# A change to a kernel

A Trainium2 kernel in raw Bass. Each change is traced through the code before it is run; then its result is given, and at the end why.

## The inputs

From the reference program:

~~~python
kernel_name = 'mk_cond_resid_d4_seqx_r4_1e3813'
~~~

The reference program's inputs, by name, type and shape:

~~~text
x: float32 [16, 256, 256]
cond_1024: float32 [16, 256]
L0_cond_Wx: float32 [256, 256]
L0_cond_Wh: float32 [256, 256]
L0_cond_b: float32 [256]
L1_cond_Wx: float32 [256, 1024]
L1_cond_Wh: float32 [256, 1024]
L1_cond_b: float32 [1024]
L2_cond_gate_w: float32 [768, 4]
L2_cond_gate_b: float32 [4]
L2_cond_time_w: float32 [256, 8]
L2_cond_time_b: float32 [8]
L2_cond_ew1: float32 [4, 256, 1024]
L2_cond_eb1: float32 [4, 1024]
L2_cond_ew2: float32 [4, 1024, 256]
L2_cond_eb2: float32 [4, 256]
L2_cond_sw1: float32 [256, 1024]
L2_cond_sb1: float32 [1024]
L2_cond_sw2: float32 [1024, 256]
L2_cond_sb2: float32 [256]
L3_cond_base_up: float32 [256, 256]
L3_cond_base_down: float32 [256, 256]
L3_cond_ln_gamma: float32 [256]
L3_cond_ln_beta: float32 [256]
L3_cond_W1: float32 [256, 256]
L3_cond_bias1: float32 [256]
L3_cond_W2: float32 [256, 8192]
L3_cond_bias2: float32 [8192]
~~~

## The kernel

This version passes the check below. Parts that the changes do not touch are left out, as marked.

~~~python
from contextlib import ExitStack
import concourse.bass as bass
import numpy as np
from concourse import mybir
F32 = mybir.dt.float32
F16 = mybir.dt.float16
I32 = mybir.dt.int32
ALU = mybir.AluOpType
ACT = mybir.ActivationFunctionType
AX_X = mybir.AxisListType.X
P = 128
B, T, D = 16, 256, 256
C = D // P
U = 16
NB = T // U
G = 8
H = 4
E = 4
SHARED = E
F = 1024
M = F // P
# ... lines 22 to 35 left out
def build_program(nc, a, out, scratch):
    ctx = ExitStack()
    with ctx:
# ... lines 39 to 44 left out
        WE = sb("WE", [P, 2 * (E + 1), 2, C * F], F16)
# ... lines 46 to 50 left out
        stage = [sb(f"stage{i}", [P, 2048], F32) for i in range(2)]
# ... lines 52 to 69 left out
        to = sb("to", [P, C * B], F32)
# ... lines 71 to 77 left out
        blocksum = sb("blocksum", [P, C * B, NB], F32)
# ... lines 79 to 99 left out
        cond = sb("cond", [B, D], F32)
        sq, ln = gel[0:B, 0, :], gel[0:B, 1, :]
        st = sb("st", [B, 4], F32)
        lnwb = GH[0:B].rearrange("b i h n -> b (i h n)").bitcast(F32)
        gamma, beta = lnwb[:, 0:D], lnwb[:, D:2 * D]
        lnT = sb("lnT", [P, C, B], F32)
        bias1 = sb("bias1", [P, C], F32)
        hidT = sb("hidT", [P, C, 2, B], F32)
        low_f = sb("low_f", [P, LOW_N], F32)
        low_bias = sb("low_bias", [P, LOW_N], F32)
        rows = sb("rows", [P, 2, Q * C, R, LOW_D], F16)
        bank = [ctx.enter_context(nc.psum_tensor(f"bank{i}", [P, 512], F32)) for i in range(8)]
        FIG, OB = bank[0:2], bank[2:4]
        RB, HB, YB = bank[4], bank[5:7], bank[7]
        low_bank = HB[0][:, 256:256 + LOW_N]
        x_bank = [bank[0:4], [*bank[5:8], bank[1]]]
        mid_bank = [bank[0:2], bank[6:8]]
        place = [0]
        def late(*shape):
            n = int(np.prod(shape))
            place[0] += n
            flat = seq[:, 2 * (place[0] - n):2 * place[0]].bitcast(F32)
            names = ["i", "j", "k", "l"][:len(shape)]
            return flat.rearrange(f"p ({' '.join(names)}) -> p {' '.join(names)}", **dict(zip(names, shape)))
        lg, pr, rank, w_be = [late(E, B) for _ in range(4)]
        g1, g2 = late(B), late(B)
        before = late(E, E, B)
        oh, oh_s = late(2, E, B), late(2, E, B)
        wmask = late(E, 3, B)
        wprod = late(2, E, 3, B)
        wslot = late(2, 3, B)
        tmp_bm, b1sel = late(2, B, M), late(2, B, M)
        tmp_y = late(C, 3 * B)
        ybias = late(C, 3, B)
        idx_f = late(2, B)
        xhl_flat = XHL[:].rearrange("p h c b t -> p (h c b t)")
        xin = xhl_flat.bitcast(F32).rearrange("p (s b d) -> p s b d", s=2, b=B)
        w2_in = stage[1].rearrange("p (c n) -> p c n", c=C)
        dead = stage[0]
        down, up, upT = [dead[:, i * C * D:(i + 1) * C * D].rearrange("p (c n) -> p c n", c=C) for i in range(3)]
        low = [stage[1][0:K3, 512 * i:512 * (i + 1)].bitcast(F16) for i in range(4)]
        adead = WE[:].rearrange("p j h n -> p (j h n)")
        X3 = seq[:, 2 * place[0]:2 * place[0] + 4096].rearrange("p (s h c t) -> p s h c t", s=4, h=2, c=C)
        MH = adead[:, 6144:8192].rearrange("p (s h c t) -> p s h c t", s=2, h=2, c=C)
        fdead = adead[:, 8192:16384].bitcast(F32)
        weff_f = fdead[:, 0:2048].rearrange("p (s q c n) -> p s q c n", s=2, q=2, c=C)
        beside = 2 * place[0] + 4096
        assert beside + 3072 <= 12288
        weff_home = {(0, 0): seq[:, beside:beside + 1024], (1, 0): seq[:, beside + 1024:beside + 2048],
                     (0, 1): seq[:, beside + 2048:beside + 3072], (1, 1): adead[:, 0:1024]}
        weff = {at: home.rearrange("p (h c n) -> p h c n", h=2, c=C) for at, home in weff_home.items()}
        early_f = dead[:, 3 * C * D:4 * C * D].rearrange("p (c n) -> p c n", c=C)
        EARLY = ((0, 0), (0, 1), (1, 0))
# ... lines 153 to 159 stand in the diff
            pe_cond v_cond a_cond v_gate pe_gate a_gate v_xr v_x2p v_sum
            a_xr p_xr pe_rx pe_r a_rh  p_rlo p_x1 p_x1h p_x1l
            ld_gate_bias p_gate_bias a_fig_seed a_o_seed pe_fig pe_o a_fig v_ig v_c2 a_tc v_hh v_h2 v_hl v_x2
            pe_h a_g v_gh v_gl pe_d v_y
            pe_mod v_seg v_oh v_wm v_idx v_ln a_ln v_own p_b1 p_bias pe_w2 v_low a_low v_lowlo ld_bias2
            pe_ad v_ad v_x3 pe_e0 pe_e1 v_e0 v_e1 a_e0 a_e1 v_w0 v_w1 a_x3 p_x3
            pe_id pe_mid a_mid v_mid pe_out a_out""".split()
        s = {n: sem(n) for n in names}
        block = ctx.enter_context(nc.Block())
        PIECE = 256
        N_RNN, N_LSTM, N_MATRIX = 1, 16, 8
        LSTM_SPLIT = N_RNN + N_LSTM
        SHARED_SPLIT = LSTM_SPLIT + 2 * N_MATRIX
        ALL_SPLIT = SHARED_SPLIT + 2 * E * N_MATRIX
        def rnn_piece():
            flat = lambda t: t.rearrange("p w c n -> p (w c n)")
            return flat(rnn_raw), S_RNN, flat(RW[:, HI]), flat(RW[:, LO])
        def lstm_piece(i):
            w, c, gate = i // 8, i // 4 % 2, i % 4
            scale = (S_LSTM, S_LSTM / 2)[w] * (2 if gate == 3 else 1)
            at = slice(gate * D, (gate + 1) * D)
            return (stage[w][:, (i % 8) * PIECE:(i % 8 + 1) * PIECE], scale, LW[:, HI, w, c, at], LW[:, LO, w, c, at])
        def shared_piece(i):
            w, at = i // N_MATRIX, slice(i % N_MATRIX * PIECE, (i % N_MATRIX + 1) * PIECE)
            j = 2 * SHARED + w
            return stage[w][:, at], (S_W1, S_W2)[w], WE[:, j, HI, at], WE[:, j, LO, at]
        def expert_piece(j, i):
            at = slice(i * PIECE, (i + 1) * PIECE)
            part_ = lambda h: WE[:, bass.ds(j, 1), h, at].rearrange("p o n -> p (o n)")
            return stage[0][:, at], S_W1, part_(HI), part_(LO)
        EXPERT_WINDOWS = (2, 4, 5, 6, 7, 9, 11, 12)
        def x_tiles(half, i):
            return X[:, i % C, 4 * (i // C):4 * (i // C) + 4, half * P:(half + 1) * P]
        def in_slot(b, slot):
            return b * 8 + (16 - 8 * slot)
        def in_quarter(b, r):
            return b * 4 + (16 - 4 * r)
        cols = lambda name, k: a[name].rearrange("(m p) -> p m", p=P)
        def small_tables(engine):
            small = [(sb1[:, :], cols("L2_cond_sb1", M)), (sb2[:, :], cols("L2_cond_sb2", C)),
                     (gate_w[:, :, :], a["L2_cond_gate_w"].rearrange("(f p) e -> p f e", p=P)),
                     (time_w[:, :, :], a["L2_cond_time_w"].rearrange("(c p) e -> p c e", p=P)),
                     (gate_b[:, :], a["L2_cond_gate_b"].rearrange("(e o) -> e o", o=1)),
                     (time_b[:, :], a["L2_cond_time_b"].rearrange("(k e) -> e k", k=2)),
                     ]
            small += [(eb1[:, e, :], a["L2_cond_eb1"][e].rearrange("(m p) -> p m", p=P)) for e in range(E)]
            small += [(eb2[:, e, :], a["L2_cond_eb2"][e].rearrange("(m p) -> p m", p=P)) for e in range(E)]
            assert len(small) == N_SMALL
            for dst, src in small:
                engine.dma_start(dst, src).then_inc(s["ld_small"], 16)
        def adapter_steps(engine, step):
            first, turns = 3, 2
            for b in range(first):
                step(b, b, b > 0, True, True, True)
            for i in range(turns):
                for k in range(4):
                    step(i * 4 + (first + k), (first + k) % 4, True, True, True, True)
            for b in range(first + 4 * turns, B + 1):
                step(b, b % 4, True, b < B, b + 1 < B, b + 2 < B)
        @block.sync
        def _(sp):
            with nc.allow_non_contiguous_dma(reason="small tables, once"):
                sp.dma_start(cond[:, :], a["cond_1024"]).then_inc(s["ld_cond"], 16)
                wide = lambda w: w.rearrange("(c p) n -> p c n", p=P)
                def load_x(half, quarter):
                    some = slice(4 * quarter, 4 * quarter + 4)
                    sp.dma_start(xin[:, half, some, :], a["x"][some, half * P:(half + 1) * P, :].rearrange("b t d -> t b d")
                                 ).then_inc(s[f"ld_x{half * 4 + quarter}"], 16)
                for quarter in range(4):
                    load_x(0, quarter)
                for w, name in enumerate(("L0_cond_Wx", "L0_cond_Wh")):
                    sp.dma_start(rnn_raw[:, w], wide(a[name])).then_inc(s["ld_rnn"], 16)
                sp.wait_ge(s["g_const"], 3)
                for row in (0, 32):
                    sp.dma_start(bias_rows[row:row + 1, 0:4 * D],
                                 a["L1_cond_b"].rearrange("(a n) -> a n", a=1)).then_inc(s["ld_bias"], 16)
                    sp.dma_start(bias_rows[row:row + 1, 4 * D:5 * D],
                                 a["L0_cond_b"].rearrange("(a n) -> a n", a=1)).then_inc(s["ld_bias"], 16)
                for w, name in enumerate(("L1_cond_Wx", "L1_cond_Wh")):
                    sp.dma_start(stage[w][:, :].rearrange("p (c n) -> p c n", c=C), wide(a[name])
                                 ).then_inc(s[f"ld_stage{w}"], 16)
                for quarter in range(4):
                    load_x(1, quarter)
                for i, tile in enumerate(FIG_TILES + O_TILES):
                    sp.dma_start(gate_bias[:, i:i + 1], a["L1_cond_b"][tile * P:(tile + 1) * P].rearrange("(p o) -> p o", o=1)
                                 ).then_inc(s["ld_gate_bias"], 16)
                small_tables(sp)
                sp.wait_ge(s["v_wlo"], N_RNN + N_LSTM // 2)
                sp.dma_start(stage[0][:, :].rearrange("p (c n) -> p c n", c=C), wide(a["L2_cond_sw1"])
                             ).then_inc(s["ld_stage0"], 16)
# ... lines 250 to 276 stand in the diff
                sp.wait_ge(s["a_low"], Q * C)
                sp.wait_ge(s["v_lowlo"], Q * C)
                for g in range(Q * C):
                    for place, h in enumerate((HI, LO, HI) if g // C in LEFT else (HI, HI, LO)):
                        for t in range(4):
                            at = g % C * P + t * LOW_D
                            dst = scratch[place, :, g // C, at:at + LOW_D].rearrange("(b r) d -> b r d", r=R)
                            sp.dma_start(dst, rows[32 * t:32 * t + B, h, g]).then_inc(s["st_scratch"], 16)
                sp.wait_ge(s["st_scratch"], N_SCRATCH)
            def load_low(b, r):
                sp.dma_start(low[r], scratch[:, bass.ds(b * R, R), :, :].rearrange("h r q d -> h r (q d)")
                             ).then_inc(s[f"ld_low{r}"], 16)
            def store_out(b, slot):
                sp.wait_ge(s["a_out"], b * 2 + 2)
                sp.dma_start(out[bass.ds(b, 1), :, :].rearrange("o (k p) d -> p (o k) d", p=P),
                             y4[:, slot]).then_inc(s[f"st_out{slot}"], 16)
            def step(b, r, prev, this, next1, next2):
                if not isinstance(b, int) or b + 4 < B:
                    sp.wait_ge(s["pe_e1"], b + 1)
                    load_low(b + 4, r)
                if prev:
                    store_out(b - 1, (r + 1) % 2)
            for b in range(4):
                load_low(b, b)
            adapter_steps(sp, step)
            for slot in range(2):
                sp.wait_ge(s[f"st_out{slot}"], 16 * (B // 2))
        @block.gpsimd
        def _(pool):
            nc.gpsimd.memset(idf[:], 0.0).then_inc(s["g_const"], 1)
            nc.gpsimd.memset(id64[:], 0.0).then_inc(s["g_const"], 1)
            nc.gpsimd.memset(bias_rows[:], 0.0).then_inc(s["g_const"], 1)
            pool.wait_ge(s["g_const"], 3)
            for ident, one in ((idf, 1.0), (id64, S_AD)):
                nc.gpsimd.affine_select(out=ident[:], in_=ident[:], compare_op=ALU.not_equal, fill=one,
                                        base=0, pattern=[[-1, P]], channel_multiplier=1
                                        ).then_inc(s["g_const"], 1)
            def rnn_step(blk, r):
                n = blk * U + r
                slot = r % 2
                x = X[:, :, :, bass.ds(blk * U + r, 1)].rearrange("p c b o -> p (c b o)")
                h = rf[:, slot].rearrange("p c b -> p (c b)")
                x1 = x1s[:, slot].rearrange("p c b -> p (c b)")
                pool.wait_ge(s["a_rh"], n + 1)
                nc.gpsimd.tensor_tensor(RH[:, slot, LO], rf[:, slot], RH[:, slot, HI], ALU.subtract
                                        ).then_inc(s["p_rlo"], 1)
                nc.gpsimd.tensor_tensor(x1, x, h, ALU.add).then_inc(s["p_x1"], 1)
                xs = XS[:, (r // G) % 2]
                nc.gpsimd.tensor_tensor(xs[:, HI, :, r % G, :],
                                        X[:, :, :, bass.ds(blk * U + r, 1)].rearrange("p c b o -> p c (b o)"),
                                        rf[:, slot], ALU.add).then_inc(s["p_x1h"], 1)
                pool.wait_ge(s["p_x1"], 2 * n + 1)
                pool.wait_ge(s["p_x1h"], n + 1)
                nc.gpsimd.tensor_tensor(xs[:, LO, :, r % G, :], x1s[:, slot], xs[:, HI, :, r % G, :],
# ... lines 331 to 340 left out
            for part_, scale in ((slice(0, 4), S_LSTM), (slice(4, 6), 2 * S_LSTM), (slice(6, 8), S_LSTM)):
                nc.gpsimd.tensor_scalar(gate_bias[:, part_], gate_bias[:, part_], scale, None, ALU.mult
                                        ).then_inc(s["p_gate_bias"], 1)
            for it in range(NB - 1):
# ... lines 345 to 372 left out
            pool.wait_ge(s["v_y"], NB + 1)
# ... lines 374 to 389 left out
        def _(act):
            act.sem_inc(s["a_g"], M)
            with nc.allow_non_contiguous_dma(reason="small tables, once"):
                for dst, src in ((gamma[:, :], a["L3_cond_ln_gamma"].partition_broadcast(B)),
                                 (beta[:, :], a["L3_cond_ln_beta"].partition_broadcast(B)),
                                 (bias1[:, :], cols("L3_cond_bias1", C)),
                                 (AW1[:, :, :], a["L3_cond_W1"].rearrange("(c p) n -> p c n", p=P))):
                    act.dma_start(dst, src).then_inc(s["ld_first"], 16)
# ... lines 398 to 411 left out
            act.wait_ge(s["ld_rnn"], 32)
            weight_hi(rnn_piece())
            for m in range(C):
                if m == 0:
                    act.wait_ge(s["pe_cond"], 3)
                    act.wait_ge(s["ld_first"], 16 * N_FIRST)
# ... lines 418 to 452 left out
                                         [P, tiles.stop - tiles.start, steps * B]), ACT.Copy).then_inc(s[done], 1)
            def seeds(it, u, last):
                if u % H == H - 1 and not (last and u >= U - 2 * H):
                    seed(it * U + u + 1, FIG[u // H % 2], slice(0, 6), H, "a_fig_seed")
                if u % G == G - 1 and not last:
                    seed(it * U + u + 1, OB[u // G], slice(6, 8), G, "a_o_seed")
            def x_hi(blk, c):
                act.wait_ge(s["pe_rx"], blk)
                nc.scalar.activation(XR[:, HI, c], X[:, c, :, blk * U:(blk + 1) * U].rearrange("p b t -> p t b"),
                                     ACT.Copy).then_inc(s["a_xr"], 1)
            def gelu(tile, m, scale, bias, banks):
                act.wait_ge(s["pe_h"], tile + 1)
                act.wait_ge(s["v_gl"], tile - 1)
                nc.scalar.activation(gel[:, m % 2, :], banks[m % len(banks)][:, 0:256], ACT.Gelu_apprx_tanh,
                                     scale=scale, bias=bias).then_inc(s["a_g"], 1)
            def shared_gelu(tile, m):
                act.wait_ge(s["pe_h"], tile + 1)
                act.wait_ge(s["v_gl"], tile - 1)
                nc.scalar.activation(gel[:, m % 2, :], HB[m % 2][:, 0:256], ACT.Gelu_apprx_tanh,
                                     scale=1 / S_W1, bias=sb1[:, m:m + 1])
                act.wait_ge(s["pe_d"], tile - 3)
                nc.scalar.activation(GH[:, m % 4, HI], HB[m % 2][:, 0:256], ACT.Gelu_apprx_tanh,
                                     scale=1 / S_W1, bias=sb1[:, m:m + 1]).then_inc(s["a_g"], 1)
            piece = 0
            for r in range(U):
                rnn_step(0, r)
                if r in X_HI_FIRST:
                    x_hi(1, X_HI_FIRST.index(r))
                for _ in range(LSTM_PIECES[r]):
                    if piece % 8 == 0:
                        act.wait_ge(s[f"ld_stage{piece // 8}"], 16)
                    weight_hi(lstm_piece(piece))
                    piece += 1
            def block_steps(it, first, last, matrix=False):
                for u in range(U):
                    lstm_gates(it, u)
                    if not last:
                        rnn_step(it + 1, u)
                    lstm_cell(it, u)
                    seeds(it, u, last)
                    if not first:
                        for kind, m in FILL[u]:
                            if kind == "h":
                                shared_gelu(it * M + m, m)
                    if it < NB - 2 and u in X_HI:
                        x_hi(it + 2, X_HI.index(u))
                    for i in SHARED_PIECES[u] if first else ():
                        if i % N_MATRIX == 0:
                            act.wait_ge(s[f"ld_stage{i // N_MATRIX}"], 32)
                        if i == 0:
                            act.wait_ge(s["v_const"], 6)
                        weight_hi(shared_piece(i))
                    if matrix and u == HI_WINDOW:
# ... lines 506 to 513 stand in the diff
                nc.scalar.activation(rows[:, HI, bass.ds(g, 1)].rearrange("p o r d -> p d (o r)"),
                                     low_f[:].rearrange("p (d r) -> p d r", r=R), ACT.Copy, scale=S_LOW
                                     ).then_inc(s["a_low"], 1)
            block_steps(0, True, False)
            for it in range(1, 2 * E + 1):
                block_steps(it, False, False, matrix=True)
            for it in range(2 * E + 1, NB - 1):
                block_steps(it, False, False)
            block_steps(NB - 1, False, True)
            for m in range(M):
                shared_gelu(NB * M + m, m)
                if m == 1:
                    act.wait_ge(s["v_gate"], 3)
                    nc.scalar.activation(pr, lg, ACT.Exp).then_inc(s["a_gate"], 1)
                    nc.scalar.preload_act_table_set(GELU_TANH_SET)
            act.wait_ge(s["p_b1"], 2 * E - 1)
            def x3_hi(b, slot):
                if not isinstance(b, int) or b >= 4:
                    act.wait_ge(s["pe_id"], b - 3)
                nc.scalar.activation(X3[:, slot, HI], X[:, :, bass.ds(b, 1), :].rearrange("p c o t -> p c (o t)"),
                                     ACT.Copy).then_inc(s["a_x3"], 1)
            def weff_hi(n, b, slot, first):
                act.wait_ge(s[f"v_e{n}"], b + 1)
                if not first:
                    act.wait_ge(s[("pe_mid", "pe_out")[n]], b * 2 - 2)
                src = early_f if (n, b) in EARLY else weff_f[:, slot, n]
                nc.scalar.activation(weff[slot, n][:, HI], src, ACT.Copy).then_inc(s[f"a_e{n}"], 1)
            def routed_pair(i):
                for n in range(4 * M):
                    j = n % (2 * M)
                    slot, m = j // M, j % M
                    gelu((NB + 1) * M + i * (4 * M) + n, j, 1 / S_W1,
                         b1sel[:, slot, bass.ds(i * 2 + n // (2 * M), 1), m:m + 1].rearrange("p a b -> p (a b)"),
                         bank[0:4])
                    if i == EARLY_PAIR and n in (12, 20, 28):
                        e = EARLY[n // 8 - 1]
                        weff_hi(*e, e[1], True)
            for i in range(B // 2 - 1):
                routed_pair(i)
            act.wait_ge(s["v_x3"], 6 + 6 * 2)
            for b in range(2):
                x3_hi(b, b)
            routed_pair(B // 2 - 1)
            nc.scalar.preload_act_table_set(GELU_SET)
            def step(b, r, prev, this, next1, next2):
                slot = r % 2
                if next2:
                    x3_hi(b + 2, (r + 2) % 4)
                if this:
                    for m in range(C):
                        act.wait_ge(s["pe_mid"], b * 2 + m + 1)
                        if m == 0 and (not isinstance(b, int) or b >= 2):
                            act.wait_ge(s["v_mid"], b * 2 - 2)
                        nc.scalar.activation(mid[:, slot, m, :], mid_bank[slot][m][:, 0:256], ACT.Gelu,
# ... lines 568 to 581 left out
        def _(dve):
# ... lines 583 to 593 left out
            def weight_lo(n, piece):
                view, scale, hi, lo = piece
                dve.wait_ge(s["a_whi"], n + 1)
                V.scalar_tensor_tensor(lo, view, scale, hi, ALU.mult, ALU.subtract).then_inc(s["v_wlo"], 1)
# ... lines 598 to 605 left out
            dve.wait_ge(s["ld_cond"], 16)
# ... lines 607 to 626 left out
            dve.wait_ge(s["ld_first"], 16 * N_FIRST)
# ... lines 628 to 633 left out
            dve.wait_ge(s["ld_bias"], 64)
# ... lines 635 to 646 left out
            def split_x2(blk, piece):
                at = bass.ds(blk * U, U)
                if piece == 0:
                    dve.wait_ge(s["v_x2"], blk * U + U)
                    V.tensor_copy(xhl[:, HI, :, at], xcb[:, :, at]).then_inc(s["v_x2p"], 1)
                elif piece == 1:
                    dve.wait_ge(s["v_x2p"], blk * 2 + 1)
                    V.tensor_tensor(xhl[:, LO, :, at], xcb[:, :, at], xhl[:, HI, :, at], ALU.subtract
                                    ).then_inc(s["v_x2p"], 1)
                else:
                    half = slice((piece - 2) * B, (piece - 1) * B)
                    V.reduce_sum(blocksum[:, half, bass.ds(blk, 1)], xcb[:, half, at], AX_X).then_inc(s["v_sum"], 1)
            def split_last(part_):
                lo, hi_, at = ((0, 12, 0), (12, U, 2))[part_]
                t = slice((NB - 1) * U + lo, (NB - 1) * U + hi_)
                dve.wait_ge(s["v_x2"], (NB - 1) * U + hi_)
                V.tensor_copy(xhl[:, HI, :, t], xcb[:, :, t]).then_inc(s["v_x2p"], 1)
                dve.wait_ge(s["v_x2p"], (NB - 1) * 2 + at + 1)
                V.tensor_tensor(xhl[:, LO, :, t], xcb[:, :, t], xhl[:, HI, :, t], ALU.subtract
                                ).then_inc(s["v_x2p"], 1)
            def add_y(blk):
                dve.wait_ge(s["pe_d"], blk * M + 2 * M)
                at = bass.ds(blk * U, U)
                V.scalar_tensor_tensor(xcb[:, :, at], YB[:, :].rearrange("p (a t) -> p a t", t=U), 1 / S_W2,
                                       xcb[:, :, at], ALU.mult, ALU.add).then_inc(s["v_y"], 1)
# ... lines 672 to 675 left out
            def split_g(tile, m):
# ... lines 677 to 679 left out
                dve.wait_ge(s["v_gh"], tile + 1 - (NB + 1) * M)
# ... lines 681 to 728 left out
            def cut_sums(h):
                if h == HI:
                    dve.wait_ge(s["v_x2p"], 2 * (NB - 1))
                for k, (lo, hi_) in enumerate(spans):
                    free(V.reduce_sum(part[:, h, k, :], xhl[:, h, :, lo:hi_], AX_X))
            def seg_sums():
                dve.wait_ge(s["v_sum"], 2 * (NB - 1))
                for seg, (lo, hi_) in enumerate(((0, cut[0]), (cut[0] + 1, cut[1]), (cut[1] + 1, NB - 1))):
# ... lines 737 to 770 left out
            def add_bias(g):
                dve.wait_ge(s["pe_w2"], g + 1)
                dve.wait_ge(s["ld_bias2"], g * 64 + 64)
                V.tensor_tensor(low_f[:], low_bank, low_bias[:], ALU.add).then_inc(s["v_low"], 1)
# ... lines 775 to 779 left out
            def block_steps(it, first, last, xr, matrix=False):
                for u in range(U):
# ... lines 782 to 791 left out
                    for i in SHARED_PIECES[u] if first else ():
                        weight_lo(LSTM_SPLIT + i, shared_piece(i))
# ... lines 794 to 797 left out
                    if matrix and u in EXPERT_WINDOWS:
                        i = EXPERT_WINDOWS.index(u)
                        weight_lo((it - 1) * N_MATRIX + (SHARED_SPLIT + i), expert_piece(it - 1, i))
# ... lines 801 to 807 left out
            dve.wait_ge(s["ld_small"], 16 * N_SMALL)
            for it in range(1, 2 * E + 1):
                block_steps(it, False, False, True, matrix=True)
            for it in range(2 * E + 1, NB - 2):
                block_steps(it, False, False, True)
            block_steps(NB - 2, False, False, False)
            block_steps(NB - 1, False, True, False)
            split_last(1)
            for k in (2, 3):
                split_x2(NB - 1, k)
# ... lines 818 to 829 left out
            def split_next():
                m = next(tail_tile)
                shared_lo(NB * M + m, m)
# ... lines 833 to 838 left out
            ahead = pr.rearrange("p (j o) b -> p j o b", o=1).to_broadcast([P, E, E, B])
            ours = pr.rearrange("p (o e) b -> p o e b", o=1).to_broadcast([P, E, E, B])
            link(V.tensor_tensor(before, ahead, ours, ALU.is_gt))
# ... lines 842 to 859 left out
            add_y(NB - 1)
# ... lines 861 to 890 left out
            def routed_split(i, n):
                split_g((NB + 1) * M + i * (4 * M) + n, n)
            def routed_out(b, k, seg):
                lo, hi_ = SEGMENTS[seg]
                if seg == 0:
                    dve.wait_ge(s["pe_d"], (NB + 1) * M + b * (2 * M) + (k + 1) * M)
# ... lines 897 to 911 left out
            def weff_lo(n, b, slot):
                dve.wait_ge(s[f"a_e{n}"], b + 1)
                src = early_f if (n, b) in EARLY else weff_f[:, slot, n]
                V.tensor_tensor(weff[slot, n][:, LO], src, weff[slot, n][:, HI], ALU.subtract
                                ).then_inc(s[f"v_w{n}"], 1)
            def early_matrix(n):
                k, stage_ = divmod(n - 8, 8)
# ... lines 919 to 974 left out
        def _(pe):
# ... lines 976 to 983 left out
            pe.wait_ge(s["ld_cond"], 16)
# ... lines 985 to 1010 left out
            pe.wait_ge(s["ld_first"], 16 * N_FIRST)
# ... lines 1012 to 1028 left out
                                     lambda h: XR[:, h, c].rearrange("p t b -> p (t b)"), False)
                last.then_inc(s["pe_rx"], 1)
            def rnn_step(blk, r):
                n = blk * U + r
                old = (r + 1) % 2
                z = RB[:, :].rearrange("p (m t b) -> p m t b", m=C, t=U)
                if not isinstance(n, int) or n > 0:
                    pe.wait_ge(s["a_rh"], n)
                for m in range(C):
                    for c in range(C):
                        for h in (HI, LO):
                            MM(z[:, m, r], RW[:, h, 1, c, m * P:(m + 1) * P], RH[:, old, HI, c],
                               start=False, stop=False, skip_group_check=True)
                if not isinstance(n, int) or n > 0:
                    pe.wait_ge(s["p_rlo"], n)
                for m in range(C):
                    for c in range(C):
                        last = MM(z[:, m, r], RW[:, HI, 1, c, m * P:(m + 1) * P], RH[:, old, LO, c],
                                  start=False, stop=(c == C - 1), skip_group_check=True)
                last.then_inc(s["pe_r"], 1)
            def lstm_step(blk, u):
                n = blk * U + u
                old = (u + 1) % 2
                def tile_at(bank_, steps, i, tile):
                    at = i * steps * B + u % steps * B
                    return bank_[:, at:at + B], tile
                fig = [tile_at(FIG[u // H % 2], H, i, tile) for i, tile in enumerate(FIG_TILES)]
                o = [tile_at(OB[u // G], G, i, tile) for i, tile in enumerate(O_TILES)]
                if not isinstance(n, int) or n > 0:
                    pe.wait_ge(s["v_hh"], n)
                for gates, done in ((fig, "pe_fig"), (o, "pe_o")):
                    for z, tile in gates:
                        for c in range(C):
                            for h in (HI, LO):
                                MM(z, LW[:, h, 1, c, tile * P:(tile + 1) * P], LH[:, old, HI, c],
                                   start=False, stop=False, skip_group_check=True)
                    if gates is fig and (not isinstance(n, int) or n > 0):
                        pe.wait_ge(s["v_hl"], n)
                    for z, tile in gates:
                        for c in range(C):
                            last = MM(z, LW[:, HI, 1, c, tile * P:(tile + 1) * P], LH[:, old, LO, c],
                                      start=False, stop=(c == C - 1), skip_group_check=True)
                    last.then_inc(s[done], 1)
            def hidden(tile, w, x, bank_, free):
                free()
                for c in range(C):
                    last = three(bank_[:, 0:256], lambda h: w(h, c), lambda h: x(h, c), c == 0, c == C - 1)
                last.then_inc(s["pe_h"], 1)
            def down_(tile, j, w, first, last_, ybank):
                pe.wait_ge(s["v_gl"], tile + 1)
                for c in range(C):
                    last = three(ybank[:, c * 256:(c + 1) * 256], lambda h: w(h, c),
                                 lambda h: GH[:, j % 4, h], first and c == 0, last_)
                last.then_inc(s["pe_d"], 1)
# ... lines 1083 to 1088 stand in the diff
                hidden(tile, lambda h, c: SW1[:, h, c, m * P:(m + 1) * P],
                       lambda h, c: XHL[:, h, c, :, bass.ds(blk * U, U)], HB[m % 2], free)
# ... lines 1091 to 1101 stand in the diff
                              w2_in[:, c, t * LOW_N:(t + 1) * LOW_N], start=(c == 0), stop=(c == C - 1),
                              skip_group_check=True)
                if c == C - 1:
                    last.then_inc(s["pe_w2"], 1)
            def lstm_x(bank_, i, tile, group, steps, fresh):
                n = (steps.stop - steps.start) * B
                z = bank_[:, i * n:(i + 1) * n]
                if fresh:
                    MM(z, bias_pad[:, tile * P:(tile + 1) * P], ones_pad[:, 0:n], start=(i == 0), stop=False,
                       skip_group_check=True)
                for c in range(C):
                    three(z, lambda h: LW[:, h, 0, c, tile * P:(tile + 1) * P],
                          lambda h: XS[:, group, h, c, steps].rearrange("p t b -> p (t b)"), False)
            def fig_x(turn, i):
                part_ = turn % (U // H)
                if i == 0 and turn >= 2:
                    pe.wait_ge(s["a_fig_seed"], turn - 1)
                lstm_x(FIG[part_ % 2], i, FIG_TILES[i], part_ * H // G, slice(part_ * H % G, part_ * H % G + H),
                       turn < 2)
            def o_x(turn, i):
                if i == 0 and turn >= 2:
                    pe.wait_ge(s["a_o_seed"], turn - 1)
                lstm_x(OB[turn % 2], i, O_TILES[i], turn % 2, slice(0, G), turn < 2)
            pe.wait_ge(s["v_wlo"], N_RNN)
            pe.wait_ge(s["v_const"], 5)
            pe.wait_ge(s["v_cond"], 3)
            pe.wait_ge(s["a_cond"], 2)
            rnn_x(0)
            for r in range(U):
                rnn_step(0, r)
                if r in X_STEPS:
                    transpose_x(1, r - X_STEPS[0])
                if r >= FIG_STEP:
                    if r == FIG_STEP:
                        pe.wait_ge(s["p_x1l"], H)
                        pe.wait_ge(s["v_wlo"], N_RNN + N_LSTM // 2)
                        pe.wait_ge(s["v_const"], 6)
                    fig_x(0, r - FIG_STEP)
            pe.wait_ge(s["a_rh"], U)
            rnn_x(1)
            pe.wait_ge(s["p_x1l"], U)
            for i in range(C):
                o_x(0, i)
            pe.wait_ge(s["v_wlo"], LSTM_SPLIT)
            pe.wait_ge(s["v_x"], 12)
            def modulation():
                pe.wait_ge(s["v_seg"], 1)
                pe.wait_ge(s["a_rh"], T)
                for k in range(2):
                    for c in range(C):
                        last = MM(RB[0:E, (1 + k) * B:(2 + k) * B], time_w[:, c, k * E:(k + 1) * E],
                                  silu[:, c * B:(c + 1) * B], start=(k == c == 0), stop=(c == C - 1),
                                  skip_group_check=True)
                last.then_inc(s["pe_mod"], 1)
            def logits():
                pe.wait_ge(s["v_gate"], 1)
                pe.wait_ge(s["v_seg"], 2)
                for f in range(6):
                    MM(RB[0:E, 0:B], gate_w[:, f, :], gate_in[:, f // 2, (f % 2) * B:(f % 2 + 1) * B],
                       start=False, stop=False, skip_group_check=True)
            def last_logits():
                pe.wait_ge(s["v_sum"], 2 * NB)
                for c in range(C):
                    last = MM(RB[0:E, 0:B], gate_last[:, c, :], blocksum[:, c * B:(c + 1) * B, NB - 1],
                              start=False, stop=(c == C - 1), skip_group_check=True)
                last.then_inc(s["pe_gate"], 1)
            def spread_logits():
                pe.wait_ge(s["v_gate"], 2)
                MM(RB[:, P:P + E * B], ones_e[:, :], lg_diag[:].rearrange("p e b -> p (e b)"), start=True, stop=True,
                   skip_group_check=True).then_inc(s["pe_gate"], 1)
            def block_steps(it, first, last, rx, matrix=False):
                for u in range(U):
                    lstm_step(it, u)
                    if not last:
                        rnn_step(it + 1, u)
                    elif u == 7:
                        modulation()
                    elif u == 11:
                        logits()
                    if u == 0:
                        pe.wait_ge(s["p_x1l"], it * U + U)
                    part_ = (u // H + 1) % (U // H)
                    if part_ > 0 or not last:
                        if u == U - H:
                            pe.wait_ge(s["p_x1l"], it * U + (U + G))
                        for i in ((0, 1), (2,), (3, 4), (5,))[u % H]:
                            fig_x(it * (U // H) + u // H + 1, i)
                    if u == 0:
                        for i in range(C):
                            o_x(2 * it + 1, i)
                    if u == U - 1 and not last:
                        for i in range(C):
                            o_x(2 * it + 2, i)
                    if not first:
                        for kind, m in FILL[u]:
                            if kind == "h":
                                shared_hidden(it - 1, m)
                            else:
                                shared_down(it - 1, m)
                    if matrix:
                        if u in LOW_WINDOWS:
                            done = [m for kind, m in sum(FILL[:u], []) if kind == "h" and m % 2 == 0][-1]
                            low_rank(it - 1, LOW_WINDOWS.index(u), (it - 1) * M + (M + done))
                if rx:
# ... lines 1206 to 1212 stand in the diff
                block_steps(it, False, False, True)
            block_steps(NB - 2, False, False, False)
            block_steps(NB - 1, False, True, False)
            for j in range(M + 2):
                if j < M:
                    shared_hidden(NB - 1, j)
                if j == 0:
                    last_logits()
                if j == 1:
                    spread_logits()
                if j >= 2:
                    shared_down(NB - 1, j - 2)
            pe.wait_ge(s["ld_updown"], 32)
            pe.wait_ge(s["a_g"], (NB + 1) * M)
            for l in range(C):
                for kk in range(C):
                    last = nc.tensor.transpose(bank[5][:, l * 256 + kk * P:l * 256 + (kk + 1) * P],
                                               up[:, kk, l * P:(l + 1) * P], idf[:])
            last.then_inc(s["pe_ad"], 1)
            pe.wait_ge(s["v_idx"], 1)
            pe.wait_ge(s["v_wlo"], ALL_SPLIT)
            we = WE[:].rearrange("p j h n -> p (j h n)")
            def expert_of(b, k):
                return pe.value_load(idx[0:1, k, bass.ds(b, 1)], min_val=0, max_val=E - 1)
            def routed_hidden(b, j, expert):
                m = j % M
                tile = (NB + 1) * M + b * (2 * M) + j
                hidden(tile, lambda h, c: we[:, bass.ds(expert * (4 * C * F) + ((h * C + c) * F + m * P), P)],
                       lambda h, c: XHL[:, h, c, bass.ds(b, 1), :].rearrange("p o t -> p (o t)"),
                       bank[j % 4], lambda: pe.wait_ge(s["a_g"], tile - 3))
            def routed_down(b, j, expert):
                k, m = j // M, j % M
                if m == 0:
                    pe.wait_ge(s["v_x3"], b * 6 + 3 + 3 * k)
                down_((NB + 1) * M + b * (2 * M) + j, j,
                      lambda h, c: we[:, bass.ds(expert * (4 * M * D) + (((2 + h) * M + m) * D + c * P), P)],
                      m == 0, m == M - 1, [YB, bank[6]][k])
            def routed_pair(i, last):
                batches = [i * 2, i * 2 + 1]
                experts = {0: expert_of(i * 2, 0)}
                if not last:
                    batches.append(i * 2 + 2)
                for n in range(4 * M):
                    if i == EARLY_PAIR and n % 8 == 4 and n < 24:
                        if n == 20:
                            pe.wait_ge(s["v_ad"], 1)
                        matrix(*EARLY[n // 8], EARLY[n // 8][1], n != 12)
                    for t, job in ((n + 2, routed_hidden), (n, routed_down)):
                        p_, j = t // (2 * M), t % (2 * M)
                        if p_ < len(batches):
                            if t // M not in experts:
                                experts[t // M] = expert_of(batches[p_], j // M)
                            job(batches[p_], j, experts[t // M])
# ... lines 1266 to 1330 left out
LOW_N = 256
LOW_D = LOW_N // R
# ... lines 1333 to 1352 left out
~~~

## The check

Each version is built for the chip and then run in the instruction-level simulator with its race detector on. The run must end, and the outputs must be finite and agree with the reference within bounds. A version can fail by a data race, a semaphore race, a deadlock, NaN or inf, wrong values, a read of memory that it has not written, or a refusal by the build. The simulator fills memory that was never written with NaN and refuses most reads of bytes that still belong to an earlier tile.

## Change 1, to the kernel above

~~~diff
--- before.py
+++ after.py
@@ -153,7 +153,7 @@
         EARLY_PAIR = B // 2 - 2
         mid = fdead[:, 2048:3072].rearrange("p (s c t) -> p s c t", s=2, c=C)
         y4 = fdead[:, 3072:4096].rearrange("p (s k d) -> p s k d", s=2, k=2)
-        names = """ld_stage0 ld_stage1 ld_small ld_first ld_cond ld_bias ld_rnn
+        names = """ld_stage0 ld_stage1 ld_e0 ld_e1 ld_e2 ld_e3 ld_e4 ld_e5 ld_e6 ld_e7 ld_small ld_first ld_cond ld_bias ld_rnn
             ld_x0 ld_x1 ld_x2 ld_x3 ld_x4 ld_x5 ld_x6 ld_x7
             ld_updown ld_low0 ld_low1 ld_low2 ld_low3 st_scratch st_out0 st_out1
             a_whi v_wlo g_const v_const pe_x a_x v_x
@@ -250,27 +250,46 @@
                 sp.wait_ge(s["v_wlo"], LSTM_SPLIT)
                 sp.dma_start(stage[1][:, :].rearrange("p (m n) -> p m n", m=M), wide(a["L2_cond_sw2"])
                              ).then_inc(s["ld_stage1"], 16)
-                for j in range(2 * E):
-                    def load_expert():
-                        sp.wait_ge(s["v_wlo"], SHARED_SPLIT + j * N_MATRIX if j else LSTM_SPLIT + N_MATRIX)
-                        src = a[("L2_cond_ew1", "L2_cond_ew2")[j % 2]][j // 2]
-                        sp.dma_start(stage[0][:, :].rearrange("p (c n) -> p c n", c=(C, M)[j % 2]), wide(src)
-                                     ).then_inc(s["ld_stage0"], 16)
-                    if j == 0:
-                        load_expert()
-                        sp.wait_ge(s["v_wlo"], SHARED_SPLIT)
+                def load_piece(i):
+                    j, k = divmod(i, N_MATRIX)
+                    sp.wait_ge(s["v_wlo"], SHARED_SPLIT + i + 1 - N_MATRIX if j else LSTM_SPLIT + k + 1)
+                    src = a[("L2_cond_ew1", "L2_cond_ew2")[j % 2]][j // 2]
+                    at = slice(k * PIECE, (k + 1) * PIECE)
+                    if j % 2 == 0:
+                        c, cols_ = divmod(k * PIECE, F)
+                        src = src[c * P:(c + 1) * P, cols_:cols_ + PIECE]
                     else:
-                        sp.wait_ge(s["pe_w2"], j)
-                        sp.wait_ge(s["v_low"], j)
-                    for t in range(4):
-                        at = j * 1024 + t * LOW_N
-                        sp.dma_start(low_bias[32 * t:32 * t + 32, :],
-                                     a["L3_cond_bias2"][at:at + LOW_N].partition_broadcast(2 * B)
-                                     ).then_inc(s["ld_bias2"], 16)
-                    sp.dma_start(w2_in, wide(a["L3_cond_W2"])[:, :, j * 1024:(j + 1) * 1024]
+                        src = src[k * P:(k + 1) * P, :]
+                    sp.dma_start(stage[0][:, at], src).then_inc(s[f"ld_e{k}"], 16)
+                def load_low_part(j, k):
+                    if k == 0:
+                        if j == 0:
+                            sp.wait_ge(s["v_wlo"], SHARED_SPLIT)
+                        else:
+                            sp.wait_ge(s["pe_w2"], j)
+                            sp.wait_ge(s["v_low"], j)
+                        for t in range(4):
+                            at = j * 1024 + t * LOW_N
+                            sp.dma_start(low_bias[32 * t:32 * t + 32, :],
+                                         a["L3_cond_bias2"][at:at + LOW_N].partition_broadcast(2 * B)
+                                         ).then_inc(s["ld_bias2"], 16)
+                    at = slice(k * LOW_N, (k + 1) * LOW_N)
+                    sp.dma_start(w2_in[:, :, at], wide(a["L3_cond_W2"])[:, :, j * 1024 + k * LOW_N:j * 1024 + (k + 1) * LOW_N]
                                  ).then_inc(s["ld_stage1"], 16)
-                    if j > 0:
-                        load_expert()
+                total = 2 * E * N_MATRIX
+                for i in range(N_MATRIX):
+                    load_piece(i)
+                for k in range(4):
+                    load_low_part(0, k)
+                ahead = N_MATRIX
+                for it in range(1, NB - 1):
+                    for k in range(8):
+                        if ahead < total:
+                            load_piece(ahead)
+                            ahead += 1
+                        if it < 2 * E and k == 8 - 1:
+                            for q in range(4):
+                                load_low_part(it, q)
                 sp.wait_ge(s["v_wlo"], ALL_SPLIT)
                 for dst, name in ((down, "L3_cond_base_down"), (up, "L3_cond_base_up")):
                     sp.dma_start(dst, wide(a[name])).then_inc(s["ld_updown"], 16)
@@ -506,8 +525,7 @@
                         low_hi(it - 1)
                     if matrix and u in EXPERT_WINDOWS:
                         i = EXPERT_WINDOWS.index(u)
-                        if i == 0:
-                            act.wait_ge(s["ld_stage0"], it * 16 + 32)
+                        act.wait_ge(s[f"ld_e{i}"], 16 * it)
                         weight_hi(expert_piece(it - 1, i))
             def low_hi(g):
                 act.wait_ge(s["v_low"], g + 1)
@@ -1083,6 +1101,8 @@
             def shared_hidden(blk, m):
                 tile = blk * M + (M + m)
                 def free():
+                    if blk == 0 and m == 0:
+                        pe.wait_ge(s["v_wlo"], LSTM_SPLIT + N_MATRIX)
                     if m == 0:
                         pe.wait_ge(s["v_x2p"], blk * 2 + (4 if blk == NB - 1 else 2))
                     pe.wait_ge(s["a_g"], tile - 1)
@@ -1091,11 +1111,13 @@
             def shared_down(blk, m):
                 if m == 0:
                     pe.wait_ge(s["v_y"], blk + 1)
+                    if blk == 0:
+                        pe.wait_ge(s["v_wlo"], SHARED_SPLIT)
                 down_(blk * M + (M + m), m, lambda h, c: SW2[:, h, m, c * P:(c + 1) * P],
                       m == 0, m == M - 1, YB)
             def low_rank(g, c, tile):
                 if c == 0:
-                    pe.wait_ge(s["ld_stage1"], g * 16 + 48)
+                    pe.wait_ge(s["ld_stage1"], g * 64 + 96)
                     pe.wait_ge(s["a_g"], tile + 1)
                 for t in range(4):
                     last = MM(low_bank[32 * t:32 * t + 32, :], hidT[:, c].rearrange("p o b -> p (o b)"),
@@ -1206,7 +1228,6 @@
                     pe.wait_ge(s["a_rh"], it * U + 2 * U)
                     rnn_x(it + 2)
             block_steps(0, True, False, True)
-            pe.wait_ge(s["v_wlo"], SHARED_SPLIT)
             for it in range(1, 2 * E + 1):
                 block_steps(it, False, False, True, matrix=True)
             for it in range(2 * E + 1, NB - 2):
~~~

### Trace

1. Hunks, in order.
 (a) `names`: eight new semaphores, `ld_e0` to `ld_e7`.
 (b) SP: whole-matrix `load_expert` becomes `load_piece(i)`, 256 columns of `stage[0]` each. The `w2_in` load becomes four column quarters on `ld_stage1`. `low_bias` loads stay four per group. The order of expert loads and low loads changes.
 (c) ACT: the one wait `ld_stage0 >= it*16+32` becomes a wait per piece, `ld_e{i} >= 16*it`.
 (d) PE `shared_hidden`: new wait on `v_wlo` at `LSTM_SPLIT + N_MATRIX`, for blk 0, m 0.
 (e) PE `shared_down`: new wait at `SHARED_SPLIT`, for blk 0, m 0. `low_rank` waits `g*64+96`.
 (f) PE: `pe.wait_ge(s["v_wlo"], SHARED_SPLIT)` after block 0 is removed.

2. Constants and names. LSTM_SPLIT = 1+16 = 17, SHARED_SPLIT = 33, ALL_SPLIT = 33+64 = 97. The names list holds 102 entries and grows to 110, against the 256 hardware semaphores per core that the Trainium skill's overview gives, of which some are reserved. `ahead`, `total` and `it` on SP are plain locals, and `wide` is defined above inside the same `with`.

3. Shapes of `load_piece`. The old layout of `stage[0]` for ew1 is `(c n)` with n = 1024. Piece k starts at column 256k, and `divmod(k * PIECE, F)` gives k=0 (0,0), k=3 (0,768), k=4 (1,0), k=7 (1,768). The source `src[c*P:(c+1)*P, cols_:cols_+256]` is [128,256], equal to the destination. For ew2 the layout is `(m n)` with n = 256, so piece k is row block k: `src[k*P:(k+1)*P, :]`, also [128,256]. `j % 2` and `j // 2` choose the same matrix as before, and `expert_piece(j, i)` reads `stage[0][:, i*256:(i+1)*256]`. Data and place agree.

4. Is a piece of `stage[0]` overwritten while still read? For j = 0 the previous holder is the shared piece k, whose `weight_lo(LSTM_SPLIT + i, ...)` brings `v_wlo` to 18+k. SP waits for 17+k+1 = 18+k. For i = 8 (j=1, k=0) the wait is 33+8+1-8 = 34, the count after expert piece 0. For i = 35 it is 61, after piece 27, whose k is also 3. For i = 63 it is 89, after piece 55. `weight_lo` itself waits `a_whi >= n+1`, so the ACT read of that piece is done as well. The overwrite is ordered after both readers.

5. Does the ACT wait see the right load? In block `it` the matrix index is j = it-1, and piece i of that matrix is the (j+1)th DMA on `ld_e{i}`: 16*it. Could two DMAs be in flight on one of these semaphores and mix their partial increments, the hazard the Trainium skill's DMA page describes? The load for j+1 on slot k is issued only after `weight_lo` of slot k at j, which follows the ACT wait for the full count at j. So only one is in flight, and every wait is for the full multiple of 16.

6. `ld_stage0` now gets only L1_Wx and sw1: 16, then 32. The printed waits are 16 (LSTM pieces) and 32 (shared pieces), both reachable. The printed wait above 32 is the replaced one. Left-out lines cannot be checked here.

7. `ld_stage1`: Wh 16, sw2 32, then four quarters per group, 64 each. Group 0 ends at 96, group 1 at 160, group 7 at 544. `low_rank` waits g*64+96: 96, 160, 544. Can a later quarter fill an earlier wait? Group j is issued only after `pe_w2 >= j`, which follows `low_rank(j-1)`, so no. ACT's wait for 32 precedes group 0, because that group waits `v_wlo >= 33`, which all sixteen shared pieces precede. That same wait frees `stage[1]` from the sw2 pieces.

8. Quarter shapes: `w2_in[:, :, at]` is [128,2,256], and the source columns j*1024+k*256 match `t * LOW_N` in `low_rank`. `low_bias` is still guarded by `v_low >= j`, placed at k == 0 before its four DMAs; `w2_in` is guarded by `pe_w2 >= j`. Both removed waits therefore reappear.

9. Can the new order on SP deadlock? Pieces 0..7 need `v_wlo` 18..25, and group 0 needs 33, all from block 0. Trip it=1: pieces 8..15 need 34..41, from DVE in block 1, whose ACT source waits `ld_e{i} >= 16`, already issued. Then group 1 needs `pe_w2 >= 1` and `v_low >= 1`, following `low_rank(0)` in PE's block 1, whose data was issued before piece 8. Trip it=4: pieces 32..39 need 58..65, produced in block 4 from pieces 24..31 issued at it=3; group 4 is needed first in block 5. Trip it=7: pieces 56..63 need 82..89, from block 7; group 7 is used in block 8. Trips 8..14 issue nothing, since `ahead` is 64 and `it < 2 * E` is false. Block 8 brings `v_wlo` to 97 for the next SP wait. Every dependency points to an earlier block or an earlier SP entry; there is no cycle.

10. The removed PE wait. What did it protect? SW1 and SW2 in `WE`, and indirectly anything ACT and DVE did before. `shared_hidden(0, 0)` now waits 25: all eight sw1 pieces, both halves, because `weight_lo` follows `weight_hi`. `shared_down(0, 0)` waits 33 for sw2. Later m run after these on the same engine. `FILL` is left out, but the `m == 0` calls carry the existing waits on `v_x2p` and `v_y` and the YB start flag, so the passing scheme puts them first. `isinstance`-style dynamic indices are not a problem for `blk == 0`, since the loop is a Python `range`.

11. Does PE touch another bank or table too early? The HB banks were read in the prologue; 25 on `v_wlo` implies ACT and DVE reached their shared pieces in block 0, past the prologue loops. `low_rank(0)` reaches 33 through `ld_stage1`, because SP issued it after `v_wlo >= 33`. YB is behind both `v_y` and 33. These orders are transitive through completed increments.

12. Afterwards, `down` and `up` still overwrite `stage[0]` only after `ALL_SPLIT`. All the changed DMAs are plain fp32 copies from SP with partitions in dim 0, legal there.

13. Weighing: no fault is found. The riskiest new access is the early overwrite of a 256-column piece of `stage[0]`, closed by `sp.wait_ge(s["v_wlo"], SHARED_SPLIT + i + 1 - N_MATRIX if j else LSTM_SPLIT + k + 1)`. Next is the moved PE read of SW1, closed by the wait in `free()`. The remaining doubt is the left-out lines. The forecast is a pass.

Verdict before the run: it passes the check (chance of passing: 90 in 100).

### Result

The version passed the check. It also gave the right result on a Trainium2 chip.

## Why change 1 passed

A near version failed with a semaphore race:

~~~text
SemaphoreRace: Activation (I-3002) waits for semaphore $100 ld_stage0 >= 48, which can be met by SP (I-97) (incremented it to 48) and also by SP (I-111) (incremented it to 160): on hardware the wait may pass after either.
~~~

From that version to this one:

~~~diff
--- before.py
+++ after.py
@@ -154,5 +154,5 @@
         mid = fdead[:, 2048:3072].rearrange("p (s c t) -> p s c t", s=2, c=C)
         y4 = fdead[:, 3072:4096].rearrange("p (s k d) -> p s k d", s=2, k=2)
-        names = """ld_stage0 ld_stage1 ld_small ld_first ld_cond ld_bias ld_rnn
+        names = """ld_stage0 ld_stage1 ld_e0 ld_e1 ld_e2 ld_e3 ld_e4 ld_e5 ld_e6 ld_e7 ld_small ld_first ld_cond ld_bias ld_rnn
             ld_x0 ld_x1 ld_x2 ld_x3 ld_x4 ld_x5 ld_x6 ld_x7
             ld_updown ld_low0 ld_low1 ld_low2 ld_low3 st_scratch st_out0 st_out1
@@ -261,5 +261,5 @@
                     else:
                         src = src[k * P:(k + 1) * P, :]
-                    sp.dma_start(stage[0][:, at], src).then_inc(s["ld_stage0"], 16)
+                    sp.dma_start(stage[0][:, at], src).then_inc(s[f"ld_e{k}"], 16)
                 def load_low_part(j, k):
                     if k == 0:
@@ -526,5 +526,5 @@
                     if matrix and u in EXPERT_WINDOWS:
                         i = EXPERT_WINDOWS.index(u)
-                        act.wait_ge(s["ld_stage0"], 32 + 16 * ((it - 1) * N_MATRIX + i + 1))
+                        act.wait_ge(s[f"ld_e{i}"], 16 * it)
                         weight_hi(expert_piece(it - 1, i))
             def low_hi(g):
~~~

The likeliest place to break was the load-to-ACT handshake. `load_piece` issues pieces 0 to 7 behind `v_wlo` 18 to 25; none of these waits concerns an earlier piece's landing, so several loads can be in flight together.

The near version counted them all on `ld_stage0`. ACT's first expert wait was 32 + 16 = 48, and eight pieces carry the count from 32 to 160. The message names exactly that: the wait at 48 can be met by I-97 (to 48) and also by I-111 (to 160). The Trainium skill's DMA page gives the chip's reason: a later DMA's engine increments can fill an earlier DMA's count, so each in-flight slot needs its own semaphore. That rule and the message decide the case.

Here `.then_inc(s[f"ld_e{k}"], 16)` and `act.wait_ge(s[f"ld_e{i}"], 16 * it)` give each column slot its own count. The next load of a slot waits `SHARED_SPLIT + i + 1 - N_MATRIX`, which is 34 for piece 8: DVE's split of piece 0, itself behind ACT's split and ACT's full wait. So one load at most is outstanding per semaphore, and the same wait protects the bytes. `ld_stage1` may still carry four quarters at once, but `low_rank` waits only for each group's total, 96 to 544.

The trace in hindsight. The forecast was right, and step 5 decided it: it named the mixing of increments and closed it with the chain from the ACT wait through `weight_lo` to the next load of the slot. Step 7 closed the similar question on `ld_stage1`. The recount agrees on 102 and 110 names, 34, 61 and 89 in step 4, and 96 to 544 in step 7. Step 10's claim that `m == 0` comes first rests on `FILL`, and step 11's on prologue reads of the HB banks, both left out. The simulator and the chip run showed no failure there. Step 13 put the overwrite of `stage[0]` first; the near run shows that the semaphore was the part that broke.

To carry over. When one DMA is split into several that may be in flight together, check that no wait for a single piece uses a count that another piece's increments can supply: use one semaphore per slot, reissued only after its full count has been reached or waited for, or wait only for the group's total, with the next group ordered in the same way.
